# A change to a kernel

A Trainium2 kernel in raw Bass. Each change is traced through the code before it is run; then its result is given, and at the end why.

## The inputs

From the reference program:

~~~python
kernel_name = 'mk_cond_resid_d1_seqx_r2_cf21ce'
_drawn_inputs = setup_inputs
def setup_inputs(seed: int=0):
    np.random.seed(seed)
    _w = jnp.asarray
    def _rec_inputs():
        import jax
        import jax.numpy as jnp
        _rk = jax.random.key(seed)
        x = -0.0003929 + 0.9999 * jax.random.normal(jax.random.fold_in(_rk, 1), (32, 512, 512), jnp.float32)
        _lenS = 512 - jax.random.randint(jax.random.fold_in(_rk, 7), (32,), 0, max(1, 512 // 4) + 1, jnp.int32)
        _lenS2 = 512 - jax.random.randint(jax.random.fold_in(_rk, 8), (32,), 0, max(1, 512 // 4) + 1, jnp.int32)
        fside_Bx1x1024x16_0 = 0.00222621 + 0.99962 * jax.random.normal(jax.random.fold_in(_rk, 11), (32, 1, 512, 16), jnp.float32)
        cond_1024 = -0.00745576 + 0.997402 * jax.random.normal(jax.random.fold_in(_rk, 12), (32, 512), jnp.float32)
        return (x, fside_Bx1x1024x16_0, cond_1024)
    x, fside_Bx1x1024x16_0, cond_1024 = _rec_inputs()
    def _L0_cond_setup():
        import jax, jax.numpy as jnp
        import numpy as np
        B, F_, IN, OUT, R = (32, 256, 512, 512, 16)
        key = jax.random.key(seed)
        ks = jax.random.split(key, 6)
        x = jax.random.normal(ks[0], (B, F_, IN), dtype=jnp.float32)
        u = jax.random.normal(ks[1], (B, 1, OUT, R), dtype=jnp.float32)
        v = jax.random.normal(ks[2], (B, 1, IN, R), dtype=jnp.float32)
        b = jax.random.normal(ks[3], (B, 1, OUT), dtype=jnp.float32)
        lim = 1.0 / np.sqrt(IN)
        W = jax.random.uniform(ks[4], (OUT, IN), minval=-lim, maxval=lim, dtype=jnp.float32)
        fc_bias = jax.random.uniform(ks[5], (OUT,), minval=-lim, maxval=lim, dtype=jnp.float32)
        return {'x': x, 'u': u, 'v': v, 'b': b, 'W': W, 'fc_bias': fc_bias}
    _L0_cond_all = _L0_cond_setup()
    _L0_cond_in = {k: v for k, v in _L0_cond_all.items() if k in ('W', 'fc_bias')}
    del _L0_cond_all
    return {'x': x, 'fside_Bx1x1024x16_0': fside_Bx1x1024x16_0, 'cond_1024': cond_1024, 'L0_cond_W': _L0_cond_in['W'], 'L0_cond_fc_bias': _L0_cond_in['fc_bias']}
def setup_inputs(seed=0):
    import zlib
    import numpy as np
    out = dict(_drawn_inputs(seed))
    spreads = {}
    factors = {'fside_Bx1x1024x16_0': 8.0, 'L0_cond_fc_bias': 3.98}
    for name, (base, spread) in spreads.items():
        noise = np.random.default_rng([zlib.crc32(name.encode()), seed]).standard_normal(out[name].shape)
        drawn = base * np.exp(spread * noise) if base else spread * noise
        out[name] = jnp.asarray(drawn.astype(out[name].dtype))
    for name, factor in factors.items():
        out[name] = (out[name] * factor).astype(out[name].dtype)
    return out
~~~

## The kernel

This version passes the check below.

~~~python
from contextlib import ExitStack
import concourse.bass as bass
from concourse import mybir
P = 128
UNROLL = 4
def cond_residual_kernel(nc, x_t, w_t, factors, cond, fc_bias, out_t):
    fp32 = mybir.dt.float32
    fp32r = mybir.dt.float32r
    ALU = mybir.AluOpType
    ACT = mybir.ActivationFunctionType
    BATCHES, FEATURES, ROWS = x_t.shape
    CHUNKS = FEATURES // P
    GROUPS = BATCHES // UNROLL
    RANK = factors.shape[0] // UNROLL
    UPDATE_SCALE = 1.0 / (FEATURES * RANK)
    X_SLOTS = UNROLL
    SLOTS = 2
    TILES = 2
    TILE = P // TILES
    STACK_DMAS = 5 * TILES
    HALF = CHUNKS // 2
    PIECEWISE = 2
    WARM_UPS = 5
    PHASES = ((0, 1), (2, 3), (1, 0), (3, 2))
    ctx = ExitStack()
    with ctx:
        def sb(name, shape, dt):
            return ctx.enter_context(nc.sbuf_tensor(name, shape, dt))
        def ps(name, shape, dt):
            return ctx.enter_context(nc.psum_tensor(name, shape, dt))
        def sem(name):
            return ctx.enter_context(nc.semaphore(name))
        base_w = sb("base_w", [P, CHUNKS, FEATURES], fp32)
        full_w = sb("full_w", [P, CHUNKS, FEATURES], fp32)
        w_high = [sb(f"w_high{s}", [P, CHUNKS, FEATURES], fp32r) for s in range(SLOTS)]
        w_low = [sb(f"w_low{s}", [P, CHUNKS, FEATURES], fp32r) for s in range(SLOTS)]
        x_in = [sb(f"x_in{s}", [P, CHUNKS, ROWS], fp32) for s in range(X_SLOTS)]
        x_high = [sb(f"x_high{s}", [P, CHUNKS, ROWS], fp32r) for s in range(SLOTS)]
        x_low = [sb(f"x_low{s}", [P, CHUNKS, ROWS], fp32r) for s in range(SLOTS)]
        result = [sb(f"result{s}", [P, CHUNKS, ROWS], fp32) for s in range(SLOTS)]
        f_first = sb("f_first", [RANK, FEATURES], fp32)
        f_parts = sb("f_parts", [UNROLL * RANK, GROUPS, 3, FEATURES], fp32)
        f_stack = [sb(f"f_stack{s}", [P, 2, FEATURES], fp32r) for s in range(SLOTS)]
        cond_sb = sb("cond_sb", [P, BATCHES, CHUNKS], fp32)
        fc_sb = sb("fc_sb", [P, CHUNKS], fp32)
        bias = sb("bias", [P, BATCHES * CHUNKS], fp32)
        idle = sb("idle", [P, ROWS], mybir.dt.bfloat16)
        idle_gelu = sb("idle_gelu", [P, 1], fp32)
        update = ps("update", [P, CHUNKS, FEATURES], fp32)
        y = [ps(f"y{m}", [P, ROWS], fp32) for m in range(CHUNKS)]
        f_first_loaded = sem("f_first_loaded")
        f_loaded = [sem("f_loaded_group0"), sem("f_loaded_rest")]
        bias_loaded = sem("bias_loaded")
        w_loaded = [sem(f"w_loaded{c}") for c in range(CHUNKS)]
        x_first_loaded = [sem(f"x_first_loaded{c}") for c in range(CHUNKS)]
        x_loaded = [sem(f"x_loaded{s}") for s in range(X_SLOTS)]
        f_high_ready = sem("f_high_ready")
        f_low_ready = sem("f_low_ready")
        stacked = [sem(f"stacked{s}") for s in range(SLOTS)]
        bias_ready = sem("bias_ready")
        idle_zeroed = sem("idle_zeroed")
        update_ready = sem("update_ready")
        full_w_ready = sem("full_w_ready")
        w_high_ready = sem("w_high_ready")
        w_low_ready = sem("w_low_ready")
        x_high_ready = sem("x_high_ready")
        x_low_ready = sem("x_low_ready")
        half_summed = sem("half_summed")
        y_ready = sem("y_ready")
        gelu_ready = sem("gelu_ready")
        result_ready = sem("result_ready")
        stored = [sem(f"stored{s}") for s in range(SLOTS)]
        def made(b):
            if isinstance(b, int) and b < PIECEWISE:
                return CHUNKS * (b + 1)
            return CHUNKS * PIECEWISE + b - (PIECEWISE - 1)
        def piecewise(t, j):
            return isinstance(t, int) and UNROLL * t + j < PIECEWISE
        def batch_chunks(dram, b, chunks):
            return dram[bass.ds(b, 1)].rearrange("a (p c) f -> p (a c) f", c=CHUNKS)[:, chunks, :]
        def groups(engine, step):
            for j in range(UNROLL):
                step(0, j)
            with engine.Fori(1, GROUPS - 1) as t:
                for j in range(UNROLL):
                    step(t, j)
            for j in range(UNROLL):
                step(GROUPS - 1, j)
        def is_first(t, j):
            return isinstance(t, int) and t == 0 and j == 0
        def is_last(t, j):
            return isinstance(t, int) and t == GROUPS - 1 and j == UNROLL - 1
        def is_whole(t, j):
            return piecewise(t, j) or is_last(t, j)
        def half_rows(half):
            return slice(half * TILE, (half + 1) * TILE)
        def next_batch(t, j):
            return t + (j + 1) // UNROLL, (j + 1) % UNROLL
        def previous_batch(t, j):
            return (t, j - 1) if j else (t - 1, UNROLL - 1)
        block = ctx.enter_context(nc.Block())
        @block.sync
        def _(sp):
            def load_x(t, j):
                sp.dma_start(x_in[j][:, :, :],
                             batch_chunks(x_t, UNROLL * t + j, slice(0, CHUNKS))).then_inc(x_loaded[j], 16)
            def stack_factors(t, j):
                parts = f_parts[j * RANK:(j + 1) * RANK, bass.ds(t, 1), :, :].rearrange("r a h i -> r (a h) i")
                slot = j % SLOTS
                high, low = parts[:, 0:1, :], parts[:, 1:2, :]
                for copy in range(TILES):
                    row = copy * TILE
                    for g, sides, pair in ((0, slice(0, 2), high.to_broadcast([RANK, 2, FEATURES])),
                                           (1, slice(0, 2), parts[:, 0:2, :]),
                                           (2, slice(0, 1), low), (2, slice(1, 2), high),
                                           (3, slice(0, 2), low.to_broadcast([RANK, 2, FEATURES]))):
                        sp.dma_start(f_stack[slot][row + g * RANK:row + (g + 1) * RANK, sides, :].bitcast(fp32),
                                     pair).then_inc(stacked[slot], 16)
            sp.dma_start(f_first[:, :], factors[0:RANK, 0, :]).then_inc(f_first_loaded, 16)
            for c in range(CHUNKS):
                sp.dma_start(base_w[:, c, :], w_t[:, c, :]).then_inc(w_loaded[c], 16)
            load_x(0, 1)
            sp.dma_start(cond_sb[:, :, :], cond).then_inc(bias_loaded, 16)
            sp.dma_start(fc_sb[:, :], fc_bias).then_inc(bias_loaded, 16)
            sp.wait_ge(f_low_ready, 1)
            stack_factors(0, 1)
            stack_factors(0, 2)
            sp.dma_start(f_parts[:, 1:GROUPS, 2, :], factors[:, 1:GROUPS, :]).then_inc(f_loaded[1], 16)
            for j in range(2, X_SLOTS):
                load_x(0, j)
            def step(t, j):
                b = UNROLL * t + j
                last_group = isinstance(t, int) and t == GROUPS - 1
                if not (last_group and j >= UNROLL - 3):
                    t3, j3 = t + (j + 3) // UNROLL, (j + 3) % UNROLL
                    sp.wait_ge(update_ready, made(b + 1))
                    stack_factors(t3, j3)
                parts = [slice(0, HALF), slice(HALF, CHUNKS)]
                if is_last(t, j):
                    parts[1:] = [slice(m, m + 1) for m in range(HALF, CHUNKS)]
                for n, part in enumerate(parts):
                    sp.wait_ge(result_ready, 2 * b + n + 1)
                    sp.dma_start(batch_chunks(out_t, b, part),
                                 result[j % SLOTS][:, part, :]).then_inc(stored[j % SLOTS], 16)
                if j == 0 and not last_group:
                    sp.wait_ge(f_low_ready, t + 2)
                if not last_group:
                    load_x(t + 1, j)
            groups(sp, step)
            sp.wait_ge(stored[0], 2 * 16 * BATCHES // SLOTS)
            sp.wait_ge(stored[1], 2 * 16 * BATCHES // SLOTS + 16 * (HALF - 1))
        @block.scalar
        def _(act):
            def split_factors(t):
                act.wait_ge(f_loaded[0 if isinstance(t, int) and t == 0 else 1], 16)
                nc.scalar.activation(f_parts[:, bass.ds(t, 1), 0, :].bitcast(fp32r),
                                     f_parts[:, bass.ds(t, 1), 2, :], ACT.Copy).then_inc(f_high_ready, 1)
            def split_x(t, j):
                act.wait_ge(x_loaded[j], 16 * (t + 1) if j else 16 * t)
                b = UNROLL * t + j
                if not (isinstance(t, int) and b < SLOTS):
                    act.wait_ge(y_ready, CHUNKS * (b - 1))
                nc.scalar.activation(x_high[j % SLOTS][:, :, :], x_in[j][:, :, :],
                                     ACT.Copy).then_inc(x_high_ready, 1)
            def split_w(t, j):
                act.wait_ge(full_w_ready, made(UNROLL * t + j))
                nc.scalar.activation(w_high[j % SLOTS][:, :, :], full_w[:, :, :],
                                     ACT.Copy).then_inc(w_high_ready, 1)
            def high_pieces(b, c):
                if b == 0:
                    act.wait_ge(x_first_loaded[c], 16)
                else:
                    act.wait_ge(x_loaded[b], 16)
                nc.scalar.activation(x_high[b][:, c, :], x_in[b][:, c, :], ACT.Copy).then_inc(x_high_ready, 1)
                act.wait_ge(full_w_ready, CHUNKS * b + c + 1)
                nc.scalar.activation(w_high[b][:, c, :], full_w[:, c, :], ACT.Copy).then_inc(w_high_ready, 1)
            def gelu(t, j, m):
                b = UNROLL * t + j
                act.wait_ge(y_ready, CHUNKS * b + (m if is_whole(t, j) else m // TILES * TILES + 1) + 1)
                if m == 0 and not (isinstance(t, int) and b < SLOTS):
                    act.wait_ge(stored[j % SLOTS], 2 * 16 * (UNROLL // SLOTS * t + j // SLOTS))
                if m == 0 and is_first(t, j):
                    act.wait_ge(bias_ready, 1)
                nc.scalar.activation(result[j % SLOTS][:, m, :], y[m][:, :], ACT.Gelu,
                                     bias=bias[:, bass.ds(b * CHUNKS + m, 1)]).then_inc(gelu_ready, 1)
            for c in range(CHUNKS):
                act.dma_start(x_in[0][:, c, :],
                              x_t[0].rearrange("(p c) f -> p c f", c=CHUNKS)[:, c, :]).then_inc(x_first_loaded[c], 16)
                if c == 0:
                    act.dma_start(f_parts[:, 0, 2, :], factors[:, 0, :]).then_inc(f_loaded[0], 16)
            act.wait_ge(idle_zeroed, 1)
            nc.scalar.activation(idle_gelu[:, :], idle[:, 0:1], ACT.Gelu)
            for c in range(CHUNKS):
                high_pieces(0, c)
                if c == 0:
                    split_factors(0)
            def step(t, j):
                b = UNROLL * t + j
                last_group = isinstance(t, int) and t == GROUPS - 1
                tn, jn = next_batch(t, j)
                tp, jp = previous_batch(t, j)
                if not is_first(t, j) and not is_whole(tp, jp):
                    for m in range(TILES, CHUNKS):
                        gelu(tp, jp, m)
                if piecewise(tn, jn):
                    for c in range(CHUNKS // 2):
                        high_pieces(b + 1, c)
                elif not is_last(t, j):
                    split_x(tn, jn)
                    split_w(tn, jn)
                for m in range(CHUNKS if is_whole(t, j) else TILES):
                    gelu(t, j, m)
                if piecewise(tn, jn):
                    for c in range(CHUNKS // 2, CHUNKS):
                        high_pieces(b + 1, c)
                if j == 0 and not last_group:
                    split_factors(t + 1)
            groups(act, step)
        @block.vector
        def _(dve):
            def low_part(out, whole, high, ready):
                nc.vector.tensor_tensor(out, whole, high.bitcast(fp32), ALU.subtract).then_inc(ready, 1)
            def full_weights(chunks):
                nc.vector.scalar_tensor_tensor(full_w[:, chunks, :], update[:, chunks, :], UPDATE_SCALE,
                                               base_w[:, chunks, :], ALU.mult, ALU.add).then_inc(full_w_ready, 1)
            def low_factors(t):
                dve.wait_ge(f_high_ready, t + 1)
                low_part(f_parts[:, bass.ds(t, 1), 1, :].bitcast(fp32r), f_parts[:, bass.ds(t, 1), 2, :],
                         f_parts[:, bass.ds(t, 1), 0, :], f_low_ready)
            def pieces(b, c):
                n, one = CHUNKS * b + c + 1, slice(c, c + 1)
                dve.wait_ge(update_ready, n)
                if b == 0:
                    dve.wait_ge(w_loaded[c], 16)
                else:
                    dve.wait_ge(w_high_ready, n - CHUNKS)
                    dve.wait_ge(w_low_ready, n - CHUNKS)
                full_weights(one)
                dve.wait_ge(x_high_ready, n)
                low_part(x_low[b][:, one, :], x_in[b][:, one, :], x_high[b][:, one, :], x_low_ready)
                dve.wait_ge(w_high_ready, n)
                low_part(w_low[b][:, one, :], full_w[:, one, :], w_high[b][:, one, :], w_low_ready)
            for c in range(CHUNKS):
                pieces(0, c)
                if c == 0:
                    low_factors(0)
            dve.wait_ge(bias_loaded, 2 * 16)
            nc.vector.tensor_tensor(bias[:, :].rearrange("p (b m) -> p b m", m=CHUNKS), cond_sb[:, :, :],
                                    fc_sb[:, :].rearrange("p (a m) -> p a m", a=1)
                                    .to_broadcast([P, BATCHES, CHUNKS]), ALU.add).then_inc(bias_ready, 1)
            def add_x(t, j, chunks):
                dve.wait_ge(gelu_ready, CHUNKS * (UNROLL * t + j) + chunks.stop)
                part = result[j % SLOTS][:, chunks, :]
                nc.vector.tensor_tensor(part, part, x_in[j][:, chunks, :], ALU.add).then_inc(result_ready, 1)
            def finish_previous(t, j):
                if not is_first(t, j):
                    add_x(*previous_batch(t, j), slice(HALF, CHUNKS))
                if j == 1 and not (isinstance(t, int) and t == GROUPS - 1):
                    low_factors(t + 1)
            def step(t, j):
                b = UNROLL * t + j
                tn, jn = next_batch(t, j)
                slot = jn % SLOTS
                if piecewise(tn, jn):
                    for c in range(CHUNKS):
                        pieces(b + 1, c)
                elif not is_last(t, j):
                    dve.wait_ge(update_ready, made(b + 1))
                    dve.wait_ge(w_high_ready, made(b))
                    dve.wait_ge(w_low_ready, made(b))
                    full_weights(slice(0, CHUNKS))
                if not piecewise(t, j):
                    finish_previous(t, j)
                if not is_last(t, j) and not piecewise(tn, jn):
                    dve.wait_ge(x_high_ready, made(b + 1))
                    low_part(x_low[slot][:, :, :], x_in[jn][:, :, :], x_high[slot][:, :, :], x_low_ready)
                    dve.wait_ge(w_high_ready, made(b + 1))
                    low_part(w_low[slot][:, :, :], full_w[:, :, :], w_high[slot][:, :, :], w_low_ready)
                if piecewise(t, j):
                    finish_previous(t, j)
                add_x(t, j, slice(0, HALF))
            groups(dve, step)
            for m in range(HALF, CHUNKS):
                add_x(GROUPS - 1, UNROLL - 1, slice(m, m + 1))
        @block.gpsimd
        def _(pool):
            nc.gpsimd.memset(idle[:, :], 0.0).then_inc(idle_zeroed, 1)
        @block.tensor
        def _(pe):
            def high_high(slot, m, c):
                nc.tensor.matmul(y[m][:, :], w_high[slot][:, c, m * P:(m + 1) * P], x_high[slot][:, c, :],
                                 start=(c == 0), stop=False)
            def high_low(slot, m, c):
                nc.tensor.matmul(y[m][:, :], w_high[slot][:, c, m * P:(m + 1) * P], x_low[slot][:, c, :],
                                 start=False, stop=False)
            def low_high(slot, m, c):
                mm = nc.tensor.matmul(y[m][:, :], w_low[slot][:, c, m * P:(m + 1) * P], x_high[slot][:, c, :],
                                      start=False, stop=(c == CHUNKS - 1))
                if c == CHUNKS - 1:
                    mm.then_inc(y_ready, 1)
            def half_product(w, x, half, m, c, first, last):
                rows = half_rows(half)
                return nc.tensor.matmul(y[m][:, :], w[rows, c, m * P:(m + 1) * P], x[rows, c, :],
                                        start=first, stop=last)
            def halves(b, slot, phase):
                tiles = PHASES[phase]
                opens = phase < CHUNKS // TILES
                if opens:
                    pe.wait_ge(gelu_ready, CHUNKS * (b - 1) + max(tiles) + 1)
                else:
                    pe.wait_ge(half_summed, CHUNKS * (b - PIECEWISE) + max(tiles) + 1)
                for c in range(CHUNKS):
                    for half, m in enumerate(tiles):
                        half_product(w_high[slot], x_high[slot], half, m, c, opens and c == 0, False)
                    for half, m in enumerate(tiles):
                        half_product(w_high[slot], x_low[slot], half, m, c, False, False)
                if phase == 0:
                    pe.wait_ge(w_low_ready, made(b))
                for c in range(CHUNKS):
                    for half, m in enumerate(tiles):
                        mm = half_product(w_low[slot], x_high[slot], half, m, c, False,
                                          not opens and c == CHUNKS - 1)
                        if c == CHUNKS - 1:
                            mm.then_inc(half_summed if opens else y_ready, 1)
            def piece(b, c):
                n = CHUNKS * b + c + 1
                if c == CHUNKS - 1:
                    pe.wait_ge(x_low_ready, n)
                    pe.wait_ge(w_low_ready, n)
                    for m in range(CHUNKS):
                        high_high(b, m, c)
                        high_low(b, m, c)
                        low_high(b, m, c)
                    return
                pe.wait_ge(x_high_ready, n)
                pe.wait_ge(w_high_ready, n)
                for m in range(CHUNKS):
                    if b > 0 and c == 0:
                        pe.wait_ge(gelu_ready, CHUNKS * (b - 1) + m + 1)
                    high_high(b, m, c)
                pe.wait_ge(x_low_ready, n)
                for m in range(CHUNKS):
                    high_low(b, m, c)
                pe.wait_ge(w_low_ready, n)
                for m in range(CHUNKS):
                    low_high(b, m, c)
            def first_update(c):
                nc.tensor.matmul(update[:, c, :], f_first[:, c * P:(c + 1) * P], f_first[:, :],
                                 start=True, stop=True).then_inc(update_ready, 1)
            def rank_update(t, j):
                slot = j % SLOTS
                b = UNROLL * t + j
                uses = UNROLL // SLOTS * t + (j // SLOTS + 1 if slot else j // SLOTS)
                pe.wait_ge(stacked[slot], 16 * STACK_DMAS * uses)
                pe.wait_ge(full_w_ready, made(b - 1))
                for c in range(CHUNKS):
                    rows = half_rows(c % TILES)
                    mm = nc.tensor.matmul(update[:, c, :], f_stack[slot][rows, 0, c * P:(c + 1) * P],
                                          f_stack[slot][rows, 1, :], start=True, stop=True)
                    if piecewise(t, j) or c == CHUNKS - 1:
                        mm.then_inc(update_ready, 1)
            pe.wait_ge(idle_zeroed, 1)
            for _ in range(WARM_UPS):
                nc.tensor.matmul(y[0][:, :], idle[:, 0:P], idle[:, :], start=True, stop=True)
            pe.wait_ge(f_first_loaded, 16)
            for c in range(CHUNKS - 1):
                first_update(c)
            for c in range(CHUNKS):
                if c == 1:
                    first_update(CHUNKS - 1)
                if c == CHUNKS // 2:
                    rank_update(0, 1)
                piece(0, c)
            def step(t, j):
                b = UNROLL * t + j
                slot = j % SLOTS
                if is_first(t, j):
                    return
                if piecewise(t, j):
                    for c in range(CHUNKS):
                        if c == CHUNKS // 2:
                            rank_update(*next_batch(t, j))
                        piece(b, c)
                    return
                if not is_last(t, j):
                    rank_update(*next_batch(t, j))
                pe.wait_ge(w_high_ready, made(b))
                pe.wait_ge(x_low_ready, made(b))
                if not is_last(t, j):
                    for phase in range(CHUNKS):
                        halves(b, slot, phase)
                    return
                for m in range(CHUNKS):
                    pe.wait_ge(gelu_ready, CHUNKS * (b - 1) + m + 1)
                    for c in range(CHUNKS):
                        high_high(slot, m, c)
                        high_low(slot, m, c)
                    if m == 0:
                        pe.wait_ge(w_low_ready, made(b))
                    for c in range(CHUNKS):
                        low_high(slot, m, c)
            groups(pe, step)
def kernel(x, fside_Bx1x1024x16_0, cond_1024, L0_cond_W, L0_cond_fc_bias):
    import numpy as np
    import concourse.bacc as bacc
    from concourse import mybir as _mybir
    from concourse.bass_utils import run_bass_kernel_spmd
    x = np.asarray(x)
    batches, rows, features = x.shape
    chunks = features // P
    rank = fside_Bx1x1024x16_0.shape[-1]
    x_t = np.ascontiguousarray(x.transpose(0, 2, 1))
    w_t = np.ascontiguousarray(np.asarray(L0_cond_W).reshape(P, chunks, P, chunks).transpose(2, 3, 1, 0)
                               .reshape(P, chunks, features))
    factors = np.asarray(fside_Bx1x1024x16_0).reshape(batches // UNROLL, UNROLL, P, chunks, rank)
    factors = np.ascontiguousarray(factors.transpose(1, 4, 0, 3, 2).reshape(UNROLL * rank, batches // UNROLL, features))
    cond = np.ascontiguousarray(np.asarray(cond_1024).reshape(batches, P, chunks).transpose(1, 0, 2))
    fc_bias = np.ascontiguousarray(np.asarray(L0_cond_fc_bias).reshape(P, chunks))
    nc = bacc.Bacc("TRN2", target_bir_lowering=False, num_devices=1)
    arrays = {"x_t": x_t, "w_t": w_t, "factors": factors, "cond": cond, "fc_bias": fc_bias}
    args = [nc.dram_tensor(name, a.shape, _mybir.dt.from_np(a.dtype), kind="ExternalInput").ap()
            for name, a in arrays.items()]
    out_t = nc.dram_tensor("out_t", x_t.shape, _mybir.dt.float32, kind="ExternalOutput").ap()
    cond_residual_kernel(nc, *args, out_t)
    got = run_bass_kernel_spmd(nc, [arrays], core_ids=[0])
    return np.ascontiguousarray(got.results[0]["out_t"].transpose(0, 2, 1))
~~~

## The check

Each version is built for the chip and then run in the instruction-level simulator with its race detector on. The run must end, and the outputs must be finite and agree with the reference within bounds. A version can fail by a data race, a semaphore race, a deadlock, NaN or inf, wrong values, a read of memory that it has not written, or a refusal by the build. The simulator fills memory that was never written with NaN and refuses most reads of bytes that still belong to an earlier tile.

## Change 1, to the kernel above

~~~diff
--- before.py
+++ after.py
@@ -3,21 +3,23 @@
 from concourse import mybir
 P = 128
 UNROLL = 4
-def cond_residual_kernel(nc, x_t, w_t, factors, cond, fc_bias, out_t):
+def cond_residual_kernel(nc, x_t, w_t, first_factors, factors, cond, fc_bias, out_t):
     fp32 = mybir.dt.float32
     fp32r = mybir.dt.float32r
+    int32 = mybir.dt.int32
     ALU = mybir.AluOpType
     ACT = mybir.ActivationFunctionType
     BATCHES, FEATURES, ROWS = x_t.shape
     CHUNKS = FEATURES // P
     GROUPS = BATCHES // UNROLL
-    RANK = factors.shape[0] // UNROLL
+    RANK = factors.shape[1]
+    FIRST_ROWS = first_factors.shape[0]
+    COPIES = P // RANK
     UPDATE_SCALE = 1.0 / (FEATURES * RANK)
     X_SLOTS = UNROLL
     SLOTS = 2
     TILES = 2
     TILE = P // TILES
-    STACK_DMAS = 5 * TILES
     HALF = CHUNKS // 2
     PIECEWISE = 2
     WARM_UPS = 5
@@ -38,8 +40,12 @@
         x_high = [sb(f"x_high{s}", [P, CHUNKS, ROWS], fp32r) for s in range(SLOTS)]
         x_low = [sb(f"x_low{s}", [P, CHUNKS, ROWS], fp32r) for s in range(SLOTS)]
         result = [sb(f"result{s}", [P, CHUNKS, ROWS], fp32) for s in range(SLOTS)]
-        f_first = sb("f_first", [RANK, FEATURES], fp32)
-        f_parts = sb("f_parts", [UNROLL * RANK, GROUPS, 3, FEATURES], fp32)
+        f_first = sb("f_first", [P, FEATURES], fp32)
+        f_raw = [sb(f"f_raw{s}", [P, FEATURES], fp32) for s in range(UNROLL)]
+        f_high = [sb(f"f_high{s}", [P, FEATURES], fp32r) for s in range(SLOTS)]
+        rows = sb("rows", [P, 1], int32)
+        row_bit = sb("row_bit", [P, 2], int32)
+        low_rows = sb("low_rows", [P, 2], fp32)
         f_stack = [sb(f"f_stack{s}", [P, 2, FEATURES], fp32r) for s in range(SLOTS)]
         cond_sb = sb("cond_sb", [P, BATCHES, CHUNKS], fp32)
         fc_sb = sb("fc_sb", [P, CHUNKS], fp32)
@@ -49,14 +55,17 @@
         update = ps("update", [P, CHUNKS, FEATURES], fp32)
         y = [ps(f"y{m}", [P, ROWS], fp32) for m in range(CHUNKS)]
         f_first_loaded = sem("f_first_loaded")
-        f_loaded = [sem("f_loaded_group0"), sem("f_loaded_rest")]
+        f_first_zeroed = sem("f_first_zeroed")
+        f_loaded = [sem(f"f_loaded{s}") for s in range(UNROLL)]
+        rows_numbered = sem("rows_numbered")
+        bits_ready = sem("bits_ready")
+        low_rows_ready = sem("low_rows_ready")
         bias_loaded = sem("bias_loaded")
         w_loaded = [sem(f"w_loaded{c}") for c in range(CHUNKS)]
         x_first_loaded = [sem(f"x_first_loaded{c}") for c in range(CHUNKS)]
         x_loaded = [sem(f"x_loaded{s}") for s in range(X_SLOTS)]
         f_high_ready = sem("f_high_ready")
-        f_low_ready = sem("f_low_ready")
-        stacked = [sem(f"stacked{s}") for s in range(SLOTS)]
+        stack_ready = sem("stack_ready")
         bias_ready = sem("bias_ready")
         idle_zeroed = sem("idle_zeroed")
         update_ready = sem("update_ready")
@@ -98,43 +107,35 @@
             return t + (j + 1) // UNROLL, (j + 1) % UNROLL
         def previous_batch(t, j):
             return (t, j - 1) if j else (t - 1, UNROLL - 1)
+        def stacked_in(t, j):
+            return t + (j + 2) // UNROLL, (j + 2) % UNROLL
+        def has_stack(t, j):
+            return not (isinstance(t, int) and t == GROUPS - 1 and j >= UNROLL - 2)
         block = ctx.enter_context(nc.Block())
         @block.sync
         def _(sp):
             def load_x(t, j):
                 sp.dma_start(x_in[j][:, :, :],
                              batch_chunks(x_t, UNROLL * t + j, slice(0, CHUNKS))).then_inc(x_loaded[j], 16)
-            def stack_factors(t, j):
-                parts = f_parts[j * RANK:(j + 1) * RANK, bass.ds(t, 1), :, :].rearrange("r a h i -> r (a h) i")
-                slot = j % SLOTS
-                high, low = parts[:, 0:1, :], parts[:, 1:2, :]
-                for copy in range(TILES):
-                    row = copy * TILE
-                    for g, sides, pair in ((0, slice(0, 2), high.to_broadcast([RANK, 2, FEATURES])),
-                                           (1, slice(0, 2), parts[:, 0:2, :]),
-                                           (2, slice(0, 1), low), (2, slice(1, 2), high),
-                                           (3, slice(0, 2), low.to_broadcast([RANK, 2, FEATURES]))):
-                        sp.dma_start(f_stack[slot][row + g * RANK:row + (g + 1) * RANK, sides, :].bitcast(fp32),
-                                     pair).then_inc(stacked[slot], 16)
-            sp.dma_start(f_first[:, :], factors[0:RANK, 0, :]).then_inc(f_first_loaded, 16)
-            for c in range(CHUNKS):
-                sp.dma_start(base_w[:, c, :], w_t[:, c, :]).then_inc(w_loaded[c], 16)
+            def load_factors(t, j):
+                sp.dma_start(f_raw[j][:, :],
+                             factors[bass.ds(UNROLL * t + j, 1)].to_broadcast([COPIES, RANK, FEATURES])
+                             ).then_inc(f_loaded[j], 16)
+            sp.dma_start(f_first[0:FIRST_ROWS, :], first_factors).then_inc(f_first_loaded, 16)
+            for c in range(CHUNKS):
+                sp.dma_start(base_w[:, c, :], w_t[c]).then_inc(w_loaded[c], 16)
+                if c == 1:
+                    load_factors(0, 1)
             load_x(0, 1)
             sp.dma_start(cond_sb[:, :, :], cond).then_inc(bias_loaded, 16)
             sp.dma_start(fc_sb[:, :], fc_bias).then_inc(bias_loaded, 16)
-            sp.wait_ge(f_low_ready, 1)
-            stack_factors(0, 1)
-            stack_factors(0, 2)
-            sp.dma_start(f_parts[:, 1:GROUPS, 2, :], factors[:, 1:GROUPS, :]).then_inc(f_loaded[1], 16)
-            for j in range(2, X_SLOTS):
-                load_x(0, j)
+            load_factors(0, 2)
+            load_x(0, 2)
+            load_factors(0, 3)
+            load_x(0, 3)
             def step(t, j):
                 b = UNROLL * t + j
                 last_group = isinstance(t, int) and t == GROUPS - 1
-                if not (last_group and j >= UNROLL - 3):
-                    t3, j3 = t + (j + 3) // UNROLL, (j + 3) % UNROLL
-                    sp.wait_ge(update_ready, made(b + 1))
-                    stack_factors(t3, j3)
                 parts = [slice(0, HALF), slice(HALF, CHUNKS)]
                 if is_last(t, j):
                     parts[1:] = [slice(m, m + 1) for m in range(HALF, CHUNKS)]
@@ -142,19 +143,22 @@
                     sp.wait_ge(result_ready, 2 * b + n + 1)
                     sp.dma_start(batch_chunks(out_t, b, part),
                                  result[j % SLOTS][:, part, :]).then_inc(stored[j % SLOTS], 16)
-                if j == 0 and not last_group:
-                    sp.wait_ge(f_low_ready, t + 2)
                 if not last_group:
                     load_x(t + 1, j)
+                    if not is_first(t, j):
+                        sp.wait_ge(stack_ready, 2 * b)
+                    load_factors(t + 1, j)
             groups(sp, step)
             sp.wait_ge(stored[0], 2 * 16 * BATCHES // SLOTS)
             sp.wait_ge(stored[1], 2 * 16 * BATCHES // SLOTS + 16 * (HALF - 1))
         @block.scalar
         def _(act):
-            def split_factors(t):
-                act.wait_ge(f_loaded[0 if isinstance(t, int) and t == 0 else 1], 16)
-                nc.scalar.activation(f_parts[:, bass.ds(t, 1), 0, :].bitcast(fp32r),
-                                     f_parts[:, bass.ds(t, 1), 2, :], ACT.Copy).then_inc(f_high_ready, 1)
+            def high_factors(t, j):
+                b = UNROLL * t + j
+                act.wait_ge(f_loaded[j], 16 * (t + 1) if j else 16 * t)
+                if not (isinstance(t, int) and b < SLOTS + 1):
+                    act.wait_ge(stack_ready, 2 * (b - SLOTS))
+                nc.scalar.activation(f_high[j % SLOTS][:, :], f_raw[j][:, :], ACT.Copy).then_inc(f_high_ready, 1)
             def split_x(t, j):
                 act.wait_ge(x_loaded[j], 16 * (t + 1) if j else 16 * t)
                 b = UNROLL * t + j
@@ -186,14 +190,12 @@
             for c in range(CHUNKS):
                 act.dma_start(x_in[0][:, c, :],
                               x_t[0].rearrange("(p c) f -> p c f", c=CHUNKS)[:, c, :]).then_inc(x_first_loaded[c], 16)
-                if c == 0:
-                    act.dma_start(f_parts[:, 0, 2, :], factors[:, 0, :]).then_inc(f_loaded[0], 16)
             act.wait_ge(idle_zeroed, 1)
             nc.scalar.activation(idle_gelu[:, :], idle[:, 0:1], ACT.Gelu)
             for c in range(CHUNKS):
                 high_pieces(0, c)
-                if c == 0:
-                    split_factors(0)
+                if c == 1:
+                    high_factors(0, 1)
             def step(t, j):
                 b = UNROLL * t + j
                 last_group = isinstance(t, int) and t == GROUPS - 1
@@ -208,13 +210,15 @@
                 elif not is_last(t, j):
                     split_x(tn, jn)
                     split_w(tn, jn)
+                    if not piecewise(t, j) and has_stack(t, j):
+                        high_factors(*stacked_in(t, j))
                 for m in range(CHUNKS if is_whole(t, j) else TILES):
                     gelu(t, j, m)
                 if piecewise(tn, jn):
                     for c in range(CHUNKS // 2, CHUNKS):
                         high_pieces(b + 1, c)
-                if j == 0 and not last_group:
-                    split_factors(t + 1)
+                if piecewise(t, j):
+                    high_factors(*stacked_in(t, j))
             groups(act, step)
         @block.vector
         def _(dve):
@@ -223,10 +227,18 @@
             def full_weights(chunks):
                 nc.vector.scalar_tensor_tensor(full_w[:, chunks, :], update[:, chunks, :], UPDATE_SCALE,
                                                base_w[:, chunks, :], ALU.mult, ALU.add).then_inc(full_w_ready, 1)
-            def low_factors(t):
-                dve.wait_ge(f_high_ready, t + 1)
-                low_part(f_parts[:, bass.ds(t, 1), 1, :].bitcast(fp32r), f_parts[:, bass.ds(t, 1), 2, :],
-                         f_parts[:, bass.ds(t, 1), 0, :], f_low_ready)
+            def stack_factors(t, j):
+                b = UNROLL * t + j
+                slot = j % SLOTS
+                if isinstance(t, int) and b == 1:
+                    dve.wait_ge(low_rows_ready, 2)
+                dve.wait_ge(f_high_ready, b)
+                if not (isinstance(t, int) and b < SLOTS + 1):
+                    dve.wait_ge(update_ready, made(b - SLOTS))
+                for side in range(2):
+                    nc.vector.scalar_tensor_tensor(f_stack[slot][:, side, :], f_high[slot][:, :].bitcast(fp32),
+                                                   low_rows[:, side:side + 1], f_raw[j][:, :], ALU.mult,
+                                                   ALU.add).then_inc(stack_ready, 1)
             def pieces(b, c):
                 n, one = CHUNKS * b + c + 1, slice(c, c + 1)
                 dve.wait_ge(update_ready, n)
@@ -240,10 +252,21 @@
                 low_part(x_low[b][:, one, :], x_in[b][:, one, :], x_high[b][:, one, :], x_low_ready)
                 dve.wait_ge(w_high_ready, n)
                 low_part(w_low[b][:, one, :], full_w[:, one, :], w_high[b][:, one, :], w_low_ready)
+            nc.vector.memset(f_first[FIRST_ROWS:2 * FIRST_ROWS, :], 0.0).then_inc(f_first_zeroed, 1)
+            nc.vector.memset(f_first[2 * FIRST_ROWS:P, :], 0.0).then_inc(f_first_zeroed, 1)
+            dve.wait_ge(rows_numbered, 1)
+            bits = (2 * RANK, RANK)
+            for side in range(2):
+                nc.vector.tensor_scalar(row_bit[:, side:side + 1], rows[:, :], bits[side], None,
+                                        ALU.bitwise_and).then_inc(bits_ready, 1)
+            dve.wait_ge(bits_ready, 2)
+            for side in range(2):
+                nc.vector.tensor_scalar(low_rows[:, side:side + 1], row_bit[:, side:side + 1], -1.0 / bits[side], None,
+                                        ALU.mult).then_inc(low_rows_ready, 1)
             for c in range(CHUNKS):
                 pieces(0, c)
-                if c == 0:
-                    low_factors(0)
+                if c == 1:
+                    stack_factors(0, 1)
             dve.wait_ge(bias_loaded, 2 * 16)
             nc.vector.tensor_tensor(bias[:, :].rearrange("p (b m) -> p b m", m=CHUNKS), cond_sb[:, :, :],
                                     fc_sb[:, :].rearrange("p (a m) -> p a m", a=1)
@@ -255,8 +278,6 @@
             def finish_previous(t, j):
                 if not is_first(t, j):
                     add_x(*previous_batch(t, j), slice(HALF, CHUNKS))
-                if j == 1 and not (isinstance(t, int) and t == GROUPS - 1):
-                    low_factors(t + 1)
             def step(t, j):
                 b = UNROLL * t + j
                 tn, jn = next_batch(t, j)
@@ -276,6 +297,8 @@
                     low_part(x_low[slot][:, :, :], x_in[jn][:, :, :], x_high[slot][:, :, :], x_low_ready)
                     dve.wait_ge(w_high_ready, made(b + 1))
                     low_part(w_low[slot][:, :, :], full_w[:, :, :], w_high[slot][:, :, :], w_low_ready)
+                if has_stack(t, j):
+                    stack_factors(*stacked_in(t, j))
                 if piecewise(t, j):
                     finish_previous(t, j)
                 add_x(t, j, slice(0, HALF))
@@ -285,6 +308,7 @@
         @block.gpsimd
         def _(pool):
             nc.gpsimd.memset(idle[:, :], 0.0).then_inc(idle_zeroed, 1)
+            nc.gpsimd.iota(rows[:, :], [[0, 1]], base=0, channel_multiplier=1).then_inc(rows_numbered, 1)
         @block.tensor
         def _(pe):
             def high_high(slot, m, c):
@@ -350,10 +374,12 @@
             def rank_update(t, j):
                 slot = j % SLOTS
                 b = UNROLL * t + j
-                uses = UNROLL // SLOTS * t + (j // SLOTS + 1 if slot else j // SLOTS)
-                pe.wait_ge(stacked[slot], 16 * STACK_DMAS * uses)
-                pe.wait_ge(full_w_ready, made(b - 1))
+                pe.wait_ge(stack_ready, 2 * b)
+                if not piecewise(t, j):
+                    pe.wait_ge(full_w_ready, made(b - 1))
                 for c in range(CHUNKS):
+                    if piecewise(t, j):
+                        pe.wait_ge(full_w_ready, made(b - 2) + c + 1)
                     rows = half_rows(c % TILES)
                     mm = nc.tensor.matmul(update[:, c, :], f_stack[slot][rows, 0, c * P:(c + 1) * P],
                                           f_stack[slot][rows, 1, :], start=True, stop=True)
@@ -362,12 +388,11 @@
             pe.wait_ge(idle_zeroed, 1)
             for _ in range(WARM_UPS):
                 nc.tensor.matmul(y[0][:, :], idle[:, 0:P], idle[:, :], start=True, stop=True)
+            pe.wait_ge(f_first_zeroed, 2)
             pe.wait_ge(f_first_loaded, 16)
-            for c in range(CHUNKS - 1):
+            for c in range(CHUNKS):
                 first_update(c)
             for c in range(CHUNKS):
-                if c == 1:
-                    first_update(CHUNKS - 1)
                 if c == CHUNKS // 2:
                     rank_update(0, 1)
                 piece(0, c)
@@ -410,14 +435,16 @@
     chunks = features // P
     rank = fside_Bx1x1024x16_0.shape[-1]
     x_t = np.ascontiguousarray(x.transpose(0, 2, 1))
-    w_t = np.ascontiguousarray(np.asarray(L0_cond_W).reshape(P, chunks, P, chunks).transpose(2, 3, 1, 0)
-                               .reshape(P, chunks, features))
-    factors = np.asarray(fside_Bx1x1024x16_0).reshape(batches // UNROLL, UNROLL, P, chunks, rank)
-    factors = np.ascontiguousarray(factors.transpose(1, 4, 0, 3, 2).reshape(UNROLL * rank, batches // UNROLL, features))
+    w_t = np.ascontiguousarray(np.asarray(L0_cond_W).reshape(P, chunks, P, chunks).transpose(3, 2, 1, 0)
+                               .reshape(chunks, P, features))
+    factors = np.asarray(fside_Bx1x1024x16_0).reshape(batches, P, chunks, rank)
+    factors = np.ascontiguousarray(factors.transpose(0, 3, 2, 1).reshape(batches, rank, features))
+    first_factors = np.zeros((2 * rank, features), factors.dtype)
+    first_factors[:rank] = factors[0]
     cond = np.ascontiguousarray(np.asarray(cond_1024).reshape(batches, P, chunks).transpose(1, 0, 2))
     fc_bias = np.ascontiguousarray(np.asarray(L0_cond_fc_bias).reshape(P, chunks))
     nc = bacc.Bacc("TRN2", target_bir_lowering=False, num_devices=1)
-    arrays = {"x_t": x_t, "w_t": w_t, "factors": factors, "cond": cond, "fc_bias": fc_bias}
+    arrays = {"x_t": x_t, "w_t": w_t, "first_factors": first_factors, "factors": factors, "cond": cond, "fc_bias": fc_bias}
     args = [nc.dram_tensor(name, a.shape, _mybir.dt.from_np(a.dtype), kind="ExternalInput").ap()
             for name, a in arrays.items()]
     out_t = nc.dram_tensor("out_t", x_t.shape, _mybir.dt.float32, kind="ExternalOutput").ap()
~~~

### Trace

1. Hunks in order.
 - Signature and constants: `first_factors` added, `RANK = factors.shape[1]` = 16, `FIRST_ROWS` = 32, `COPIES` = 8.
 - Buffers: `f_parts` gone (8·3·512·4 = 49152 B per partition). `f_raw` x4 (8192 B), `f_high` x2 (4096 B), `rows`, `row_bit` and `low_rows` arrive, and `f_first` grows to 128 rows.
 - Semaphores: `f_loaded` x4, `f_first_zeroed`, `rows_numbered`, `bits_ready`, `low_rows_ready` and `stack_ready` replace `f_low_ready` and `stacked`.
 - Helpers: `stacked_in` (b+2), `has_stack`.
 - Sync: broadcast `load_factors`, `w_t[c]`, stack DMAs and three waits removed.
 - Scalar: `high_factors`. Vector: memsets, row masks, `stack_factors`. Pool: `iota`. PE: new waits in `rank_update`, all four `first_update` calls up front. Host: new layouts.

2. Host layouts. W axes are (out p, out c, in p, in c). `transpose(3, 2, 1, 0)` gives [in c, in p, out c, out p], so `w_t[c]` is the old `w_t[:, c, :]`. Factors become [b, r, c, p], the old column order. The argument list and signature agree.

3. Does the stack hold the right parts? `bits = (32, 16)`. Row p AND 32, times -1/32, is -1 or -0; side 1 uses 16. In `f_high * low_rows + f_raw`, mask -1 gives raw - high, the low part. Mask -0 gives raw, rounded by the fp32r output to the high part. Row groups 0..3 of each 64 rows get (high, high), (high, low), (low, high), (low, low), the same four products as the removed DMAs. f_raw row p holds factor row p mod 16, since 8 copies of 16 rows fill 128.

4. Are the masks written before they are read? `iota` writes `rows`, then `rows_numbered` 1. Two ANDs lead to `bits_ready` 2, and two multiplies to `low_rows_ready` 2, waited on at b == 1. The wait on `bits_ready` matters, because the Trainium skill's VectorE page says consecutive DVE ops do not make a read-after-write safe. The AND takes an integer immediate on int32. The skill says raw-bit mode uses the immediate as a raw pattern, and how the builder encodes the Python int is not printed. The name `rows` is rebound only inside PE helpers, as their own local.

5. `f_first`: the DMA fills rows 0..31 (16 real, 16 zeros from the host). Memsets fill 32..63 and 64..127, which are disjoint. PE waits `f_first_zeroed` 2 and `f_first_loaded` 16. All 128 rows are defined, and zero rows add nothing to the Gram product.

6. The factor DMA has destination [128, 512] and source [8, 16, 512] with a zero-step leading dim. Is it legal? Element counts match at 65536, a source may repeat, and the destination names each element once. It spreads over 8 engines, but the semaphore still reaches 16. The two shapes differ in rank, unlike the other DMAs here; whether the builder compares shapes is not visible. This stays a residual risk.

7. Counts. Startup stacks batch 1 and Vector step b stacks b+2, so batches 2..31 come from steps 0..29; `has_stack` is false at 30 and 31. After batch b `stack_ready` is 2b. Scalar: startup makes 1, steps 0 and 1 make 2 and 3 at their end, and steps 2..29 make 4..31, so `f_high_ready` is b. `f_loaded[0]` has no load for batch 0, so batch 4 waits 16·1; j = 1..3 waits 16(t+1). All agree.

8. Buffer reuse. f_high: batch b waits `stack_ready` 2(b-2); batch 3 waits 2, when stack 1 is done. f_stack: batch 3 waits `update_ready` made(1) = 8; batch 4 waits made(2) = 9; in the loop the formula 8+(b-2)-1 matches one increment per batch. That increment is on the last chunk's matmul, and matmuls complete in order. f_raw: reloading for b+4 follows `stack_ready` 2b, which follows `f_high_ready` b, so both readers are finished. Step 0 skips the wait, and f_raw[0] has had no reader.

9. Removed waits. Sync's `f_low_ready` waits guarded f_parts, now gone. Does `load_x(t + 1, j)` still follow the x_in readers? It comes after `result_ready` 2b+2, the second `add_x`; Vector had already waited for the Scalar split through `x_high_ready`. It does. `update_ready` on Sync guarded only f_stack.

10. PSUM. `rank_update(0, 1)` waits `made(-1) + c + 1` = c+1 on `full_w_ready` before writing update chunk c. Chunk c is one 2 KiB bank, and the count says Vector has finished reading it. Batch 2 is not piecewise and waits made(1) = 8. The early `first_update(3)` writes a fresh bank; no reader is there until count 4.

11. Startup cycles. Vector: pieces(0,0), pieces(0,1), stack 1. Stack 1 needs Scalar's `high_factors(0, 1)`, after `full_w_ready` 2, which is already given. PE then runs `rank_update(0, 1)` after piece(0,1); chunk 3 needs `full_w_ready` 4, and Vector's pieces(0,2..3) need only first updates, loads and Scalar pieces. That is free of PE.
 Step 0: Scalar makes two pieces, geluses batch 0 (needs PE piece(0,3)), makes two more, then high 2. Vector stacks 2 after pieces(1,3). PE waits for `stack_ready` 4 after piece(1,1), and nothing in that chain needs piece(1,2). Step 1: Vector's stack 3 waits for high 3, after gelu of batch 1, which needs piece(1,3). PE reaches that without stack 3.

12. Middle trip, b = 10. PE's `rank_update` of 11 needs `stack_ready` 22, from Vector step 9. That needs high 11 in Scalar step 9, placed before gelu of 9. Its load came from Sync step 7 after `result_ready` 16, given in Vector step 8 from Scalar's gelus at the start of its step 8. The chain moves strictly backwards. At the end PE step 30 needs 62, from Vector step 29; step 31 needs none. Sync's last group issues no load.

13. Engine rules. Both SBUF inputs of the new `scalar_tensor_tensor` start at partition 0, as does the scalar. Memsets start at 32 and 64. Pool touches only SBUF. Space falls.

14. Weighing: no ordering or counting fault was found. The riskiest new access is the f_raw reload, closed by `sp.wait_ge(stack_ready, 2 * b)`. The remaining doubt is builder acceptance of the mixed-rank broadcast DMA and the integer AND immediate. The forecast is that the version passes.

Verdict before the run: it passes the check (chance of passing: 83 in 100).

### Result

The version passed the check.

## Why change 1 passed

A near version failed with a data race:

~~~text
RaceCondition: Single-core race (core 0)
READ(row_bit) without proper synchronization with prior op WRITE(row_bit) which is DVE instruction #3, but this READ is only synchronized with DVE instructions through #0.
Prior Instruction I-655 : DVE TensorScalarPtr wait:S[rows_numbered]>=1 out=[dt.int32@row_bit_set:[[2, 128], [1, 1]]] in=[dt.int32@rows_set:[[1, 128], [1, 1]], 32] op0=AluOpType.bitwise_and reverse0=False op1=AluOpType.bypass reverse1=False apply_transpose=False is_tensor_scalar_addr=False is_scalar_tensor_tensor=False is_tensor_tensor_scan=False negate_second_output=False 
[cut]
~~~

From that version to this one:

~~~diff
--- before.py
+++ after.py
@@ -59,4 +59,6 @@
         f_loaded = [sem(f"f_loaded{s}") for s in range(UNROLL)]
         rows_numbered = sem("rows_numbered")
+        bits_ready = sem("bits_ready")
+        low_rows_ready = sem("low_rows_ready")
         bias_loaded = sem("bias_loaded")
         w_loaded = [sem(f"w_loaded{c}") for c in range(CHUNKS)]
@@ -229,4 +231,6 @@
                 b = UNROLL * t + j
                 slot = j % SLOTS
+                if isinstance(t, int) and b == 1:
+                    dve.wait_ge(low_rows_ready, 2)
                 dve.wait_ge(f_high_ready, b)
                 if not (isinstance(t, int) and b < SLOTS + 1):
@@ -252,7 +256,12 @@
             nc.vector.memset(f_first[2 * FIRST_ROWS:P, :], 0.0).then_inc(f_first_zeroed, 1)
             dve.wait_ge(rows_numbered, 1)
-            for side, bit in ((0, 2 * RANK), (1, RANK)):
-                nc.vector.tensor_scalar(row_bit[:, side:side + 1], rows[:, :], bit, None, ALU.bitwise_and)
-                nc.vector.tensor_scalar(low_rows[:, side:side + 1], row_bit[:, side:side + 1], -1.0 / bit, None, ALU.mult)
+            bits = (2 * RANK, RANK)
+            for side in range(2):
+                nc.vector.tensor_scalar(row_bit[:, side:side + 1], rows[:, :], bits[side], None,
+                                        ALU.bitwise_and).then_inc(bits_ready, 1)
+            dve.wait_ge(bits_ready, 2)
+            for side in range(2):
+                nc.vector.tensor_scalar(low_rows[:, side:side + 1], row_bit[:, side:side + 1], -1.0 / bits[side], None,
+                                        ALU.mult).then_inc(low_rows_ready, 1)
             for c in range(CHUNKS):
                 pieces(0, c)
~~~

The easiest place to break is the mask chain on Vector: `rows` is ANDed into `row_bit`, `row_bit` is scaled into `low_rows`, and `low_rows` is the per-partition scalar of `stack_factors`. Writer and reader share an engine, and program order does not protect them. The rule comes from the skill's VectorE page: the DRAIN does not make a same-engine read-after-write safe, and a `[P,1]` scalar was measured stale.

The near version issued each AND followed directly by its multiply, with no increment. The message names the write: `row_bit`, DVE instruction #3, op `bitwise_and` with 32, the first op after the two memsets. It says the read is synchronized only through #0. The reader is cut off; it is likely the multiply into `low_rows`.

Here both ANDs carry `.then_inc(bits_ready, 1)` and `dve.wait_ge(bits_ready, 2)` stands before either multiply. The multiplies raise `low_rows_ready`, and `dve.wait_ge(low_rows_ready, 2)` precedes the first stack. Each count is the sum of both increments, so neither wait can be met early. Whether the second pair was needed alone is not run. Among the new buffer reuses, reloading `f_raw` is held by `sp.wait_ge(stack_ready, 2 * b)`.

On a chip. No chip run of this version is shown, and a pass in the simulator leaves that open.

The trace in hindsight. The forecast was right. Step 4 decided it: it followed `rows`, `row_bit` and `low_rows` through both waits and cited the same-engine read-after-write rule, which is exactly what the near version broke. Recounting steps 7, 8, 10 and 12 gives the same values: `stack_ready` 2b, made(1) = 8, made(2) = 9, `full_w_ready` c+1, `result_ready` 16 for batch 7. Steps 4 and 6 left the integer immediate and the mixed-rank broadcast DMA open, since the builder's rules are not printed; the pass shows that build and simulator accept both and that the values agree.

To carry over. When a change adds short chains of small Vector ops that feed one another, check each producer-consumer pair for an increment and a wait whose count covers every producer, even though both ops sit on the same queue.
